# A change to a kernel

A Trainium2 kernel in raw Bass. Each change is traced through the code before it is run; then its result is given, and at the end why.

## The inputs

The reference program's inputs, by name, type and shape:

~~~text
L0_attn_x: float32 [2, 2048, 256]
L0_attn_Wq: float32 [256, 256]
L0_attn_Wk: float32 [256, 256]
L0_attn_Wv: float32 [256, 256]
L0_attn_Wo: float32 [256, 256]
L0_attn_Wqp: float32 [256, 256]
L0_attn_Wkp: float32 [256, 256]
L0_attn_lambda_raw: float32 [16]
L0_ffn_W1: float32 [8, 256, 512]
L0_ffn_b1: float32 [8, 512]
L0_ffn_W3: float32 [8, 256, 512]
L0_ffn_b3: float32 [8, 512]
L0_ffn_W2: float32 [8, 512, 256]
L0_ffn_b2: float32 [8, 256]
L0_ffn_Wg: float32 [256, 8]
L0_ffn_bg: float32 [8]
L0_ffn_Wf: float32 [256, 256]
L0_ffn_bf: float32 [256]
~~~

## The kernel

This version passes the check below. Parts that the changes do not touch are left out, as marked.

~~~python
from collections import namedtuple
from contextlib import ExitStack
import math
import numpy as np
import concourse.bass as bass
from concourse import mybir
F32 = mybir.dt.float32
F32R = mybir.dt.float32r
BF16 = mybir.dt.bfloat16
I32 = mybir.dt.int32
U32 = mybir.dt.uint32
ACT = mybir.ActivationFunctionType
ALU = mybir.AluOpType
AX = mybir.AxisListType
P = 128
B, S, D, H = 2, 2048, 256, 16
HD = D // H
T = B * S
DK = D // P
KINDS = 3
FEAT = KINDS * HD
DUO = 2
GROUPS = H // DUO
HALF = P // DUO
CH = 512
NCH = T // CH
TPC = CH // P
QUAD = 4
NQ = H // QUAD
QC = S // CH
VW = 32
NE, HID, TOPK = 8, 512, 2
# ... lines 33 to 45 left out
class Region:
    def __init__(self, first, size):
        self.next, self.last = first, first + size
    def place(self, size):
        at, self.next = self.next, self.next + -(-size // 32) * 32
        assert self.next <= self.last
        return at
# ... lines 53 to 65 left out
class Names:
    def __init__(self, nc, stack, stage):
        self.nc, self.stack, self.stage = nc, stack, stage
    def sem(self, name):
        return self.stack.enter_context(self.nc.semaphore(f"{self.stage}_{name}"))
    def sb(self, region, name, shape, dt=F32):
        size = math.prod(shape[1:]) * (2 if dt == BF16 else 4)
        return self.nc.alloc_sbuf_tensor_at(f"{self.stage}_{name}", shape, dt, offset=region.place(size))
    def ps(self, name, shape, dt=F32):
        return self.stack.enter_context(self.nc.psum_tensor(f"{self.stage}_{name}", shape, dt))
Features = namedtuple("Features", "ident s_vout s_out stored s_vp s_v s_qk s_amp s_norm s_ln last_waves last_features")
# ... lines 77 to 79 left out
def pipelined(eng, count, stages, body=2, unrolled=False):
# ... lines 81 to 83 left out
    if unrolled or loops < 2:
# ... lines 85 to 111 left out
BLOCKS = [TPC * (c + 1) for c in range(QC)]
FIRST = [sum(BLOCKS[:c]) for c in range(QC)]
STEPS = sum(BLOCKS)
QUADS = B * NQ
CHUNKS = QUADS * QC
QUAD_LOADS = 16 * (2 * DUO + 1)
MAX_TILES = [DUO * DUO * TPC * (c + 1) for c in range(QC)]
# ... lines 119 to 123 left out
SUMS = QUAD * CH // P
SWITCH, SEEN, PLACED, SETTLED, EAGER, TAIL, LAST_WAVES, LAST_FEATURES = 200, 200, 2200, 6000, 300, 6000, 6500, 5400
def chunk_of(s):
    return max(c for c in range(QC) if FIRST[c] <= s)
# ... lines 128 to 130 left out
def hidden_columns(s):
    return P * max(0, own_block(s))
def ends_chunk(s):
    return s + 1 in FIRST[1:] + [STEPS]
def units_of(s):
    return [(r, hidden_columns(s), CH) for r in range(DUO)]
UNITS = [(s, *unit) for s in range(STEPS) for unit in units_of(s)]
UNITS_TO = [sum(len(units_of(t)) for t in range(s + 1)) for s in range(STEPS)]
def units_done(step):
    return step // STEPS * len(UNITS) + UNITS_TO[step % STEPS]
def max_groups(n):
    return [(n, r, q, k) for r in range(DUO) for q in range(TPC) for k in range(n % QC + 1)]
# ... lines 143 to 148 stand in the diff
        n_ = Names(nc, stack, "att")
        self.queries, self.keys, self.loaded = quads.queries, quads.keys, quads.loaded
# ... lines 151 to 156 stand in the diff
        self.s_mt = n_.sem("max_tile_ready")
# ... lines 158 to 163 stand in the diff
    def make(self, pool):
        pool.memset(self.future[:, :], 0.0).then_inc(self.s_made, 1)
        pool.wait_ge(self.s_made, 1)
        pool.affine_select(out=self.future[:, CH - P:CH], in_=self.future[:, CH - P:CH], compare_op=ALU.is_ge, fill=MASKED, base=0,
                           pattern=[[-1, P]], channel_multiplier=1).then_inc(self.s_const, 1)
    def send(self, pe, bank, n, r, q, k, e):
        g, c = divmod(n, QC)
        if (r, q, e) == (0, 0, 0):
            pe.wait_ge(self.loaded[g % 2][c], QUAD_LOADS * (g // 2 + 1))
        width = CH if k < c else P * (q + 1)
        half = slice(HALF * e, HALF * e + FEAT)
        pe.matmul(bank[:, 0:width], self.queries[g % 2][half, c, r, P * q:P * q + P],
                  self.keys[g % 2][half, k, r, 0:width], start=True, stop=True).then_inc(self.s_mt, 1)
    def take(self, dve, bank, tile, n, r, q, k, e):
        c = n % QC
        dve.wait_ge(self.s_mt, tile + 1)
        width = CH if k < c else P * (q + 1)
        to = self.maxima[:, n % 2, (DUO * e + r) * TPC + q, k:k + 1]
        if k < c:
            dve.tensor_reduce(to, bank[:, 0:width], AX.X, ALU.max).then_inc(self.s_mr, 1)
        else:
            dve.tensor_tensor_reduce(out=bank[:, 0:width], in0=bank[:, 0:width], in1=self.future[:, CH - width:CH], scale=1.0,
                                     scalar=-NO_LIMIT, op0=ALU.add, op1=ALU.max, accum_out=to).then_inc(self.s_mr, 1)
        if tile + 1 == sum(MAX_TILES[m % QC] for m in range(n + 1)):
            dve.wait_ge(self.s_mr, tile + 1)
            if n >= 2:
# ... lines 190 to 195 stand in the diff
            if tile >= len(self.ring):
                pe.wait_ge(self.s_mr, tile - len(self.ring) + 1)
            self.send(pe, self.ring[tile % len(self.ring)], *self.early[tile])
    def take_early(self, dve):
        if self.taken == 0:
            dve.wait_ge(self.s_const, 1)
        for _ in range(DUO):
            tile, self.taken = self.taken, self.taken + 1
            self.take(dve, self.ring[tile % len(self.ring)], tile, *self.early[tile])
def prepare(nc, block, small, x, Wq, Wk, Wv, Wqp, Wkp, lambda_raw, q_parts, k_parts, v_rows, first_quad, maxima):
    with ExitStack() as stack:
        n = Names(nc, stack, "pre")
        early, late = Region(PROBS_AT, 48 * KB), Region(W1_AT, ATT_SMALL - W1_AT)
        ident = n.sb(small, "ident", [P, P])
# ... lines 210 to 255 left out
        s_absp = n.sem("abs_phase")
        s_wave = [n.sem("cosine_ready"), n.sem("sine_ready")]
        s_an = n.sem("amp_normed")
# ... lines 259 to 262 left out
        s_vout = n.sem("v_stored")
        CONSTS = 4
        WEIGHT_LOADS = 16 * (5 + GROUPS)
        Q, K = 0, 1
        STORED = 32
        HERE = P // (DUO * HD)
        rows_in = x.rearrange("b (c t p) d -> (b c) p t d", p=P, t=TPC)
        rows_v = v_rows.rearrange("(c t p) w -> c p t w", p=P, t=TPC)
        def make_waves(act, i, p):
            act.wait_ge(s_absp, i + 1)
            act.activation(waves[:, p, 0], waves[:, p, 0], ACT.Sin, bias=half_pi, scale=-PI_BELOW).then_inc(s_wave[0], 1)
            act.wait_ge(s_tanh, 2 * i + 2)
# ... lines 275 to 292 stand in the diff
            for w, src in enumerate((Wq, Wk, Wqp, Wkp)):
                sp.dma_start(raw_weights[:, w], src.rearrange("(k p) n -> p k n", p=P)).then_inc(s_w, 16)
            sp.dma_start(weight_v[:, :], Wv.rearrange("(k p) n -> p k n", p=P)).then_inc(s_w, 16)
            for duo in range(GROUPS):
                rows = slice(duo % HERE * DUO * HD, (duo % HERE + 1) * DUO * HD)
                sp.dma_start(lam[rows, duo // HERE:duo // HERE + 1],
                             lambda_raw[duo * DUO:(duo + 1) * DUO].rearrange("(o h) -> o h", o=1).to_broadcast([HD, DUO])).then_inc(s_w, 16)
            def load(i, p):
                if since(i, 2):
                    sp.wait_ge(s_xp, 2 * (i - 1))
                if since(i, 1):
# ... lines 304 to 307 left out
            def load_first_quad(i, p):
                if i < QC:
# ... lines 310 to 313 left out
            def store(i, kind, p):
# ... lines 315 to 319 left out
                for side, parts in enumerate((q_parts, k_parts)):
                    to = parts[:, kind].rearrange("n (c y) d r t -> n (y d r) c t", y=HERE)
                    sp.dma_start(at(to, i), tile[:, 2 * side:2 * side + 2]).then_inc(s_out[kind][p], 16)
# ... lines 323 to 334 left out
        def _(pe):
            pe.wait_ge(s_const, CONSTS)
            pe.wait_ge(s_w, WEIGHT_LOADS)
            def turn(i, p):
                pe.wait_ge(s_x[p], 16 * ((i >> 1) + 1))
                for k in range(DK):
                    if since(i, 1):
                        pe.wait_ge(s_v, 2 * i + (k - 1))
                    for t in range(TPC):
                        mm = pe.transpose(ps_a[k][:, t * P:(t + 1) * P], x_rows[:, p, t, k * P:(k + 1) * P], ident[:, :])
                    mm.then_inc(s_xp, 1)
            def project(i, weight, out, p, ready):
                for c in range(2):
# ... lines 348 to 352 left out
                    if i in EARLY_CHUNKS:
                        maxima.send_early(pe)
            def project_qk(i, p, side):
                if side == Q:
# ... lines 357 to 359 left out
                if side == K or since(i, 1):
                    pe.wait_ge(s_qk, 2 * i + side)
                if side == Q and since(i, 2):
                    pe.wait_ge(s_ln, 2 * i - 3)
                project(i, side, ps_q, p, s_qkp)
            def project_phase(i, p, side):
                if side == Q and since(i, 2):
                    pe.wait_ge(s_ln, 2 * (i - 1))
                if side == K or since(i, 1):
                    pe.wait_ge(s_tanh, 2 * i + side)
                project(i, 2 + side, ps_h, p, s_pp)
            def project_v(i, p):
                for half in range(2):
                    for t in range(2):
                        tokens = slice((2 * half + t) * P, (2 * half + t + 1) * P)
# ... lines 375 to 378 left out
            def sum_norm(i, p, side):
                if side == Q:
                    pe.wait_ge(s_sq, i + 1)
                    if isinstance(i, int) and i == 0:
                        pe.wait_ge(s_heads, 2)
                    pe.wait_ge(s_qk, min(2 * i + 4, 2 * NCH))
                    if since(i, 1):
                        pe.wait_ge(s_ln, 2 * i - 1)
                else:
                    pe.wait_ge(s_tanh, min(2 * i + 4, 2 * NCH) if isinstance(i, int) else 2 * i + 4)
                    if isinstance(i, int) and i == NCH - 1:
                        pe.wait_ge(s_ln, 2 * i)
                for c in range(2):
                    mm = pe.matmul((ps_q, ps_h)[side][:, c], heads_mean[:, :], amp_sq[:, 2 * side + c], start=True, stop=True)
                mm.then_inc(s_norm, 1)
            pipelined(pe, NCH, [
                (lambda i, p: project_qk(i, p, Q), 1),
# ... lines 396 to 405 stand in the diff
            act.activation(lam_tanh[:, :], lam[:, :], ACT.Tanh).then_inc(s_lam, 1)
            act.wait_ge(s_const, CONSTS)
            def phases(i, p, side):
                act.wait_ge(s_pp, 2 * i + side + 1)
                if since(i, 2):
                    act.wait_ge(s_wave[1], i - 1)
                    act.wait_ge(s_absp, i - 1)
                act.activation(phase[:, p, 2 * side:2 * side + 2], ps_h[:, :], ACT.Tanh).then_inc(s_tanh, 1)
            def square(i, p):
                act.wait_ge(s_amp, i + 1)
                if since(i, 1):
# ... lines 417 to 419 left out
                act.wait_ge(s_abs, 2 * i + 2)
                act.activation(soft[:, :], soft[:, :], ACT.Exp, scale=-1.0).then_inc(s_exp, 1)
            def soft_log(i, p):
                act.wait_ge(s_exp, i + 1)
                act.activation(soft[:, :], soft[:, :], ACT.Ln, bias=one).then_inc(s_log, 1)
            def norm_log(i, p, side):
                act.wait_ge(s_norm, 2 * i + side + 1)
                if since(i, 1):
                    act.wait_ge(s_an, i)
                act.activation(rnorm[:, 2 * side:2 * side + 2], (ps_q, ps_h)[side][:, :], ACT.Ln, bias=amp_eps).then_inc(s_ln, 1)
            def norm_exp(i, p):
# ... lines 431 to 439 stand in the diff
                (lambda i, p: norm_log(i, p, Q), 2),
                (lambda i, p: norm_log(i, p, K), 2),
                (lambda i, p: norm_exp(i, p) if i == NCH - 1 else None, 2),
                (lambda i, p: make_waves(act, i, p) if i < NCH - 1 else None, 2)])
        @block.vector
        def _(dve):
            dve.wait_ge(s_w, WEIGHT_LOADS)
            dve.tensor_copy(weights[:, :].rearrange("p w k (c d h) -> p (w k c) d h", d=HD, h=DUO),
                            raw_weights[:, :].rearrange("p w k (c h d) -> p (w k c) d h", d=HD, h=DUO)).then_inc(s_ordered, 1)
            dve.wait_ge(s_const, CONSTS)
            dve.tensor_reduce(same_head[:, :].rearrange("p (q h) -> p q h", h=DUO),
                              ident[:, :].rearrange("p (q d h) -> p q h d", d=HD, h=DUO), AX.X, ALU.add).then_inc(s_heads, 1)
# ... lines 452 to 469 left out
            def keep_v(i, p):
                for half in range(2):
                    dve.wait_ge(s_vp, 2 * i + half + 1)
                    if since(i, 1):
                        dve.wait_ge(s_vout, 16 * i)
                    dve.tensor_copy(v_sb[:, 2 * half:2 * half + 2, :, 0:HD].rearrange("p t h d -> p (t h) d"),
                                    ps_a[half][:, :].rearrange("p (t d) -> p t d", d=HD)).then_inc(s_v, 1)
            def keep_qk(i, p, side):
                dve.wait_ge(s_qkp, 2 * i + side + 1)
                if since(i, 2):
                    dve.wait_ge(s_out[0][p], STORED * (i >> 1))
# ... lines 481 to 486 stand in the diff
                absolute(dve, soft[:, mine], qk[:, p, mine]).then_inc(s_abs, 1)
            def amplitudes(i, p):
                dve.wait_ge(s_log, i + 1)
                if since(i, 2):
                    dve.wait_ge(s_an, i - 1)
                    dve.wait_ge(s_sq, i - 1)
                flat = "p c t -> p (c t)"
                dve.scalar_tensor_tensor(amp[:, p].rearrange(flat), qk[:, p].rearrange(flat), 0.0,
                                         soft[:, :].rearrange(flat), ALU.max, ALU.add).then_inc(s_amp, 1)
            def abs_phase(i, p):
                dve.wait_ge(s_tanh, 2 * i + 2)
                if since(i, 2):
                    dve.wait_ge(s_out[1][p], STORED * (i >> 1))
                absolute(dve, waves[:, p, 0], phase[:, p]).then_inc(s_absp, 1)
            def norm_amplitudes(i, p):
                dve.wait_ge(s_rn, i + 1)
                if since(i, 1):
                    dve.wait_ge(s_feat, 6 * i)
                dve.tensor_tensor(normed[:, :], amp[:, p], rnorm[:, :], ALU.mult).then_inc(s_an, 1)
# ... lines 506 to 529 stand in the diff
            pool.memset(consts[:, 1:2], AMP_EPS).then_inc(s_const, 1)
            pool.memset(consts[:, 2:3], 1.0).then_inc(s_const, 1)
            identity(pool, ident[:, :], s_const_made, s_const)
            maxima.make(pool)
        return Features(ident=ident, s_vout=s_vout, s_out=s_out, stored=STORED * NCH // 2, s_vp=s_vp, s_v=s_v, s_qk=s_qk,
                      s_amp=s_amp, s_norm=s_norm, s_ln=s_ln, last_waves=last_waves, last_features=last_features)
class Plan:
    def __init__(self):
        self.events = []
        self.free = dict(pe=0, dve=TAIL, act=TAIL, pool=0)
        self.mode = None
        self.groups = [group for n in range(CHUNKS) for group in max_groups(n)]
        self.unit = self.value = self.group = 0
        self.slots, self.turns, self.settling = [], [], []
# ... lines 544 to 551 stand in the diff
    def matmul(self, mode, ns, ready):
        if mode != self.mode:
            self.free["pe"] += SWITCH
        self.mode = mode
        return self.run("pe", ns, ready) + SEEN
    def unit_at(self, i):
        g, u = divmod(i, len(UNITS))
        s, r, first, last = UNITS[u]
        return g, s, u - (UNITS_TO[s - 1] if s else 0), last - first
    def steps_scored(self):
        g, s, u, _ = self.unit_at(self.unit)
        return g * STEPS + s
    def chunk_scored(self):
        g, s, _, _ = self.unit_at(min(self.unit, QUADS * len(UNITS) - 1))
        return g * QC + chunk_of(s)
    def slot_ready(self, count):
        return max([0] + self.slots[:len(self.slots) + count - SLOTS_PS][-count:])
    def scores_ready(self):
# ... lines 570 to 573 left out
        if s in FIRST and u == 0:
            n = g * QC + chunk_of(s)
            return max(ready, self.placed_at[n]) if n in self.placed_at else None
# ... lines 577 to 592 left out
    def values_ready(self):
        if self.value == QUADS * STEPS or self.value >= self.steps_scored():
            return None
        g, s = divmod(self.value, STEPS)
        ready = self.probs_ready(self.value)
        return max(ready, self.kept_at[g * QC + chunk_of(s) - 1]) if s in FIRST else ready
    def values(self):
        g, s = divmod(self.value, STEPS)
# ... lines 601 to 605 left out
        if ends_chunk(s):
            n = g * QC + chunk_of(s)
            self.kept_at[n] = self.run("dve", 620, self.summed_at[-1]) + SEEN // 2
            self.settling.append((self.kept_at[n] + SETTLED, n))
    def max_ready(self):
        if self.group == len(self.groups) or self.groups[self.group][0] > self.chunk_scored() + AHEAD:
            return None
        return self.slot_ready(DUO)
    def maxima(self):
        n, r, q, k = self.groups[self.group]
        ready = self.matmul("rows", max(190, 235 * (CH if k < n % QC else P * (q + 1)) // CH), self.max_ready())
        for e in range(DUO):
            self.slots.append(self.run("dve", 610 if k < n % QC else 270 + 130 * (q + 1), ready) + SEEN // 2)
            self.events.append(("max", n, r, q, k, e))
        self.group += 1
        if self.group == len(self.groups) or self.groups[self.group][0] != n:
            self.negated_at[n] = self.run("dve", 250, 0) + SEEN // 2
            self.turns.append(n)
    def turn_ready(self):
        return max(self.slot_ready(1), self.negated_at[self.turns[0]]) if self.turns else None
    def turn(self):
        ready = self.matmul("all", 300, self.turn_ready())
        n = self.turns.pop(0)
        self.slots.append(self.run("dve", 280, ready) + SEEN // 2)
        self.placed_at[n] = self.run("pool", 500, self.slots[-1]) + PLACED
        self.events.append(("turn_max", n))
    def invert(self):
        n = self.settling.pop(0)[1]
        self.run("dve", 260, 0)
        self.events.append(("invert", n))
    def made(self):
        left = 0
        while self.value < QUADS * STEPS or self.turns or self.group < len(self.groups):
# ... lines 639 to 642 left out
            scores, values, maxima, turn = self.scores_ready(), self.values_ready(), self.max_ready(), self.turn_ready()
# ... lines 644 to 649 left out
            if turn is not None and (turn <= now + EAGER or scores is None and values is None):
                self.turn()
            elif maxima is not None and maxima <= now + EAGER:
                self.maxima()
            elif values is not None and values <= now + 300 and ripe >= BATCH:
                left = BATCH - 1
                self.values()
            else:
                if scores is not None and values is not None and scores <= now + 1000:
                    values = None
                ready = [(max(at, now), i) for i, at in enumerate((scores, maxima, values, turn)) if at is not None]
                (self.scores, self.maxima, self.values, self.turn)[min(ready)[1]]()
        while self.settling:
# ... lines 663 to 670 stand in the diff
            counts[kind] += 1
            taken.append((kind, counts[kind]))
    return slots
class Quads:
    def __init__(self, nc, stack, q_parts, k_parts, v_rows):
        n_ = Names(nc, stack, "att")
        self.queries, self.keys, self.values = [], [], []
        for i, at in enumerate((EVEN, ODD)):
            quad = Region(at, 40 * KB)
            self.queries.append(n_.sb(quad, f"queries{i}", [P, QC, DUO, CH], F32R))
            self.keys.append(n_.sb(quad, f"keys{i}", [P, QC, DUO, CH], F32R))
            self.values.append(n_.sb(quad, f"values{i}", [P, S // P, QUAD * VW]))
        self.loaded = [[n_.sem(f"q_k_v_loaded{i}_{c}") for c in range(QC)] for i in range(2)]
# ... lines 684 to 686 left out
    def load(self, sp, g, c):
        row, arrived = g // NQ * QC + c, self.loaded[g % 2][c]
        for tile, rows in ((self.queries, self.rows_q), (self.keys, self.rows_k)):
            for e in range(DUO):
                sp.dma_start(tile[g % 2][HALF * e:HALF * e + FEAT, c].rearrange("f r t -> f (r t)").bitcast(F32),
                             rows[row, DUO * (g % NQ) + e]).then_inc(arrived, 16)
        sp.dma_start(self.values[g % 2][:, TPC * c:TPC * c + TPC],
                     self.rows_v[row, :, :, g % NQ * QUAD * VW:(g % NQ + 1) * QUAD * VW]).then_inc(arrived, 16)
def attend(nc, block, small, features, quads, highest, made, out_parts, inv_rows, first_weights, biases):
    plan = Plan().made()
    last_event = max(i for i, event in enumerate(plan) if event[0] == "values")
    late = [event[1] for event in plan[last_event:] if event[0] == "invert"]
    plan = [event for i, event in enumerate(plan) if i <= last_event or event[0] != "invert"]
    with ExitStack() as stack:
        n_ = Names(nc, stack, "att")
# ... lines 702 to 709 stand in the diff
        out_t = n_.sb(out_region, "out_t", [P, 2, CH])
        ps_m = highest.ring + [n_.ps("ps_m2", [P, CH])]
        ps_o = n_.ps("ps_o", [P, CH])
        ps_s = [n_.ps(f"ps_s{i}", [P, DUO, CH]) for i in range(SLOTS_S)]
        s_made = n_.sem("constants_begun")
        s_one = [n_.sem(f"ones_under_keys{i}") for i in range(2)]
        s_scores = n_.sem("scores_ready")
        s_exp = n_.sem("probs_ready")
# ... lines 718 to 725 stand in the diff
        s_bias = n_.sem("expert_biases_loaded")
        s_inv = n_.sem("inverse_ready")
        s_kept = [n_.sem(f"inverse_stored{i}") for i in range(2)]
        vacated = {"max": s_mr, "turn_max": s_row}
        def put_ones(eng, i):
            eng.wait_ge(s_made, 1)
            for e in range(DUO):
                row = HALF * e + FEAT
                eng.dma_start(keys[i][row:row + 1].rearrange("p c r t -> p (c r t)").bitcast(F32),
                              ones[0:QC * DUO * CH // (P // 2)]).then_inc(s_one[i], 16)
        def chunk_row(g, c):
            return g // NQ * QC + c
# ... lines 738 to 740 left out
        def _(sp):
            for g in range(1, QUADS + 1):
# ... lines 743 to 747 left out
                if g < QUADS:
                    for c in range(QC):
                        quads.load(sp, g, c)
                if g == 1:
                    for to, rows in first_weights:
                        sp.dma_start(to, rows).then_inc(s_expert, 16)
                if g == QUADS:
                    for to, rows in biases:
                        sp.dma_start(to, rows).then_inc(s_bias, 16)
        @block.tensor
        def _(pe):
            pe.wait_ge(features.s_v, 2 * NCH)
            slots = ring_slots(plan)
            def take():
                buffer, kind, count = slots.pop(0)
# ... lines 763 to 771 stand in the diff
                r, first, last = units_of(s)[u]
                if (g, s, u) == (0, 0, 0):
                    pe.wait_ge(features.s_ln, 2 * NCH)
                if s == 0 and u == 0 and g < 2:
                    pe.wait_ge(s_one[g], DUO * 16)
                if k == 0 and u == 0:
                    pe.wait_ge(s_m[c], 32 * (g + 1))
                unit = units_done(g * STEPS + s) - len(units_of(s)) + u
                if unit >= SLOTS_S:
                    pe.wait_ge(s_exp, unit - SLOTS_S + 1)
                for e in range(DUO):
                    half = slice(HALF * e, HALF * e + FEAT + 1)
                    mm = pe.matmul(score_tile(unit, first, last)[:, e],
                                   keys[g % 2][half, k // TPC, r, P * (k % TPC):P * (k % TPC) + P].bitcast(F32),
                                   queries[g % 2][half, c, r, first:last].bitcast(F32), start=True, stop=True)
                mm.then_inc(s_scores, 1)
            def sum_values(g, s):
# ... lines 789 to 792 left out
                if own_block(s) >= 0:
                    pe.wait_ge(s_masked, (g * QC + c) * TPC + own_block(s) + 1)
                else:
                    pe.wait_ge(s_exp, units_done(step))
                if k == 0 and step > 0:
                    pe.wait_ge(s_oc, g * QC + c)
                for e in range(DUO):
                    for r in range(DUO):
                        h = DUO * e + r
                        mm = pe.matmul(ps_o[VW * h:VW * h + VW, skip:CH], values[g % 2][:, k, VW * h:VW * h + VW],
                                       probs[:, step % PROBS, DUO * r + e, skip:CH],
                                       start=(k == 0), stop=(k == BLOCKS[c] - 1))
                mm.then_inc(s_pv, 1)
            for event, *what in plan:
                if event == "scores":
                    scores(*what)
                elif event == "values":
                    sum_values(*what)
# ... lines 811 to 817 stand in the diff
            act.wait_ge(features.s_vp, 2 * NCH)
            act.wait_ge(features.s_norm, 2 * NCH)
            act.wait_ge(features.s_amp, NCH)
            for step in range(QUADS * STEPS):
                if step == LATE_STEP:
                    features.last_waves(act)
                s = step % STEPS
                if step >= PROBS:
                    act.wait_ge(s_pv, step - PROBS + 1)
                for u, (r, first, last) in enumerate(units_of(s)):
                    unit = units_done(step) - len(units_of(s)) + u
                    act.wait_ge(s_scores, unit + 1)
                    act.activation(probs[:, step % PROBS, DUO * r:DUO * r + DUO, first:last], score_tile(unit, first, last),
                                   ACT.Exp, scale=SCALE).then_inc(s_exp, 1)
# ... lines 832 to 842 stand in the diff
                    dve.wait_ge(s_pv, g * STEPS + s + 1)
                    if n >= 2:
                        dve.wait_ge(s_store[n % 2], 32 * (n // 2))
                    dve.tensor_copy(out_t[:, n % 2], ps_o[:, :]).then_inc(s_oc, 1)
            def invert(n):
                dve.wait_ge(s_store[n % 2], 32 * (n // 2 + 1))
                if n >= 2:
                    dve.wait_ge(s_kept[n % 2], 16 * (n // 2))
                dve.reciprocal(inverse[:, n % 2], sums[:, n % 2]).then_inc(s_inv, 1)
            tile = DUO * EARLY_GROUPS
            for event, *what in plan:
                if event == "max":
# ... lines 855 to 861 stand in the diff
                        features.last_features(dve)
                elif event == "invert":
                    invert(*what)
        def last_inverses(dve):
            for n in late:
                dve.wait_ge(s_store[n % 2], 32 * (n // 2 + 1))
                if n >= 2:
                    dve.wait_ge(s_kept[n % 2], 16 * (n // 2))
                dve.reciprocal(inverse[:, n % 2], sums[:, n % 2]).then_inc(s_inv, 1)
        @block.gpsimd
        def _(pool):
# ... lines 873 to 885 stand in the diff
                    pool.wait_ge(s_exp, units_done(step))
                    pool.sem_inc(s_own, 1)
                    own = probs[:, step % PROBS, :, P * own_block(s):P * own_block(s) + P]
                    pool.affine_select(out=own, in_=own, compare_op=ALU.is_ge, fill=0.0, base=0,
                                       pattern=[[0, QUAD], [1, P]], channel_multiplier=-1).then_inc(s_masked, 1)
            def store(g, s):
                if ends_chunk(s):
                    c = chunk_of(s)
                    n = g * QC + c
                    pool.wait_ge(s_oc, n + 1)
                    if n >= 2:
                        pool.wait_ge(s_inv, n - 1)
                    pool.dma_start(sums[:, n % 2], out_t[HD:P:VW, n % 2]).then_inc(s_store[n % 2], 16)
                    pool.dma_start(out_parts[chunk_row(g, c), g % NQ], out_t[:, n % 2]).then_inc(s_store[n % 2], 16)
            def store_inverse(n):
                g, c = divmod(n, QC)
                pool.wait_ge(s_inv, n + 1)
# ... lines 903 to 909 stand in the diff
                    store(*what)
                elif event == "invert":
                    store_inverse(*what)
        def store_last_inverses(pool):
            for n in late:
                g, c = divmod(n, QC)
                pool.wait_ge(s_inv, n + 1)
                pool.dma_start(inv_rows[chunk_row(g, c), g % NQ].rearrange("h (x j) -> (h x) j", j=SUMS), inverse[:, n % 2]).then_inc(s_kept[n % 2], 16)
        return Attended(s_store=s_store, s_kept=s_kept, s_pv=s_pv, s_expert=s_expert, s_bias=s_bias,
                      first_loads=16 * len(first_weights), bias_loads=16 * len(biases),
                      last_inverses=last_inverses, store_last_inverses=store_last_inverses)
# ... lines 921 to 958 left out
def turn_rows(pe, out, rows, ident):
    for t in range(TPC):
        for k in range(DK):
            mm = pe.transpose(out[:, k, t * P:(t + 1) * P], rows[:, t, k * P:(k + 1) * P], ident)
# ... lines 963 to 975 left out
        self.before = n.sb(small, "before", [P, P], BF16)
# ... lines 977 to 1000 left out
def route(nc, block, small, features, attended, made, x, out_parts, inv_rows, later, bf, keep, sorted_rows):
    x1, weight, tile_expert, tile_in, tile_number, wo, wg, bias_g, w2, bias_f = keep
    with ExitStack() as stack:
        n = Names(nc, stack, "route")
        ident = features.ident
# ... lines 1006 to 1013 left out
        before, ones, eps, number = made.before, made.ones, made.eps, made.number
# ... lines 1015 to 1023 left out
        place = n.sb(small, "place", [P, TPC, NE])
# ... lines 1025 to 1064 left out
        def _(sp):
            for i in range(NCH):
# ... lines 1067 to 1069 left out
                last_quad = ((i // QC + 1) * NQ - 1) * QC + i % QC
                sp.wait_ge(attended.s_store[last_quad % 2], 32 * (last_quad // 2 + 1))
                sp.wait_ge(attended.s_kept[last_quad % 2], 16 * (last_quad // 2 + 1))
                for k in range(DK):
                    quads = slice(k * NQ // DK, (k + 1) * NQ // DK)
# ... lines 1075 to 1085 left out
                while i >= 1 and len(later) > loads * (NCH - 1 - i) // (NCH - 1):
                    sp.dma_start(*later.pop(0)).then_inc(s_last, 16)
# ... lines 1088 to 1095 left out
        def _(pe):
# ... lines 1097 to 1103 left out
            def turn_x1(i, p):
# ... lines 1105 to 1107 left out
                turn_rows(pe, ps_n, x1[:, i * TPC:i * TPC + TPC, 0:D], ident[:, :]).then_inc(s_np, 1)
# ... lines 1109 to 1146 left out
        def _(dve):
# ... lines 1148 to 1177 left out
            def choose(i, p):
                mine = slice(i * TPC, i * TPC + TPC)
# ... lines 1180 to 1183 left out
                for r in range(TOPK):
                    left = (gates, rest)[r]
                    top = weight[:, r, mine]
                    chosen = x1[:, mine, FIRST_EXPERT] if r == 0 else col[:, :]
# ... lines 1188 to 1195 left out
            def give_places(i, p):
                mine = slice(i * TPC, i * TPC + TPC)
                dve.wait_ge(s_count, i + 1)
                step(dve.tensor_tensor(place[:, :], ps_c[:, 0:TPC], per_expert(reached[:, :]), ALU.add))
                step(dve.tensor_tensor(reached[:, :], reached[:, :], ps_c[:, TPC], ALU.add))
                step(dve.tensor_tensor(picked[:, :], hot[:, p], place[:, :].rearrange("p (o t) e -> p o t e", o=1).to_broadcast([P, TOPK, TPC, NE]),
                                       ALU.mult))
                step(dve.tensor_reduce(chosen_place[:, :], picked[:, :], AX.X, ALU.add))
                dve.tensor_copy(places[:, :, mine], chosen_place[:, :]).then_inc(s_place, 1)
# ... lines 1205 to 1246 left out
def experts(nc, block, features, attended, routed, keep, sorted_rows, expert_rows):
    x1, tile_expert, tile_in, tile_number, w1, w3, w2, bias1, bias3, bias2, bias_f = keep
    with ExitStack() as stack:
        n = Names(nc, stack, "exp")
        ident = features.ident
        small, wide = Region(X_AT, 8 * KB), Region(EVEN + 24 * KB, 16 * KB)
# ... lines 1253 to 1304 left out
        def _(pe):
            pe.wait_ge(routed.s_tables, 1)
            pe.wait_ge(routed.s_last, routed.last_loads)
            def turn_in(s, p):
# ... lines 1309 to 1311 left out
                for k in range(DK):
                    mm = pe.transpose(ps_x[:, k], rows[:, p, k * P:(k + 1) * P], ident[:, :])
# ... lines 1314 to 1324 left out
            def turn_hidden(s, p):
# ... lines 1326 to 1328 left out
                for k in range(HK):
                    mm = pe.transpose(ps_t[:, k], hidden[:, p % 2, k * P:(k + 1) * P], ident[:, :])
# ... lines 1331 to 1416 left out
def finish(nc, block, features, routed, mixed_rows, Wf, x1, weight, expert_rows, out):
    with ExitStack() as stack:
        n = Names(nc, stack, "fin")
        ident, eps = features.ident, routed.eps
# ... lines 1421 to 1429 left out
        ps_m = n.ps("ps_m", [P, DK, CH])
# ... lines 1431 to 1437 left out
        s_mt = n.sem("mixed_t_ready")
# ... lines 1439 to 1465 left out
        def _(pe):
            pe.wait_ge(s_w, 16)
            def turn(i, p):
                pe.wait_ge(s_mix, i * TPC + TPC)
                if since(i, 1):
                    pe.wait_ge(s_mt, i)
                turn_rows(pe, ps_m, mixed[:, p], ident[:, :]).then_inc(s_mp, 1)
            def project(i, p):
                pe.wait_ge(s_mt, i + 1)
# ... lines 1475 to 1477 left out
            pipelined(pe, NCH, [(turn, 0), (project, 1)])
        @block.scalar
        def _(act):
# ... lines 1481 to 1493 left out
            def keep_mixed(i, p):
# ... lines 1495 to 1497 left out
                act.copy(mixed_t[:, p], ps_m[:, :]).then_inc(s_mt, 1)
# ... lines 1499 to 1518 left out
def program(nc, x, Wq, Wk, Wv, Wo, Wqp, Wkp, lambda_raw, W1, b1, W3, b3, W2, b2, Wg, bg, Wf, bf, out):
# ... lines 1520 to 1524 left out
    inv_rows = scratch("inv_rows", [NCH, NQ, QUAD, CH])
    sorted_rows = scratch("sorted_rows", [(NE * REGION_TILES + 1) * P, ROW])
    expert_rows = scratch("expert_rows", [TOPK * T + SLOT_TILES * P, D])
    with ExitStack() as stack:
        block = stack.enter_context(nc.Block())
        n = Names(nc, stack, "keep")
        small = Region(SMALL, SMALL_SIZE)
# ... lines 1532 to 1550 left out
        highest = Maxima(nc, attention, att_small, quads)
        features = prepare(nc, block, small, x, Wq, Wk, Wv, Wqp, Wkp, lambda_raw, q_parts, k_parts, v_rows,
                           lambda sp, c: quads.load(sp, 0, c), highest)
        made = RouteConstants(nc, stack, small)
        attended = attend(nc, block, att_small, features, quads, highest, made, out_parts, inv_rows, first_weights, biases[:2])
        attention.close()
        routed = route(nc, block, small, features, attended, made, x, out_parts, inv_rows, weight_blocks(w2, W2) + biases[2:], bf,
                       (x1, weight, tile_expert, tile_in, tile_number, wo, wg, bias_g, w2, bias_f), sorted_rows)
        mixed_rows = experts(nc, block, features, attended, routed,
                             (x1, tile_expert, tile_in, tile_number, w1, w3, w2, bias1, bias3, bias2, bias_f),
                             sorted_rows, expert_rows)
        finish(nc, block, features, routed, mixed_rows, Wf, x1, weight, expert_rows, out)
# ... lines 1563 to 1580 left out
~~~

## The check

Each version is built for the chip and then run in the instruction-level simulator with its race detector on. The run must end, and the outputs must be finite and agree with the reference within bounds. A version can fail by a data race, a semaphore race, a deadlock, NaN or inf, wrong values, a read of memory that it has not written, or a refusal by the build. The simulator fills memory that was never written with NaN and refuses most reads of bytes that still belong to an earlier tile.

## Change 1, to the kernel above

~~~diff
--- before.py
+++ after.py
@@ -143,6 +143,7 @@
 EARLY_CHUNKS = range(NCH // 2, NCH)
 EARLY_TURNS = 8
 EARLY_GROUPS = len(EARLY_CHUNKS) * EARLY_TURNS
+EARLY_ROWS = 2
 LATE_STEP = 4
 class Maxima:
     def __init__(self, nc, stack, small, quads):
@@ -151,6 +152,7 @@
         self.future = n_.sb(small, "future", [P, CH])
         self.maxima = n_.sb(small, "maxima", [P, 2, QUAD * TPC, QC])
         self.neg_max = n_.sb(small, "neg_max", [P, 2, QUAD * TPC])
+        self.max_row = n_.sb(small, "max_row", [QUAD * TPC, 2, P])
         self.ring = [n_.ps(f"ps_m{i}", [P, CH]) for i in range(2)]
         self.s_made = n_.sem("future_begun")
         self.s_const = n_.sem("future_ready")
@@ -158,6 +160,8 @@
         self.s_mr = n_.sem("max_tile_read")
         self.s_neg = n_.sem("neg_max_ready")
         self.s_turn = n_.sem("max_turned")
+        self.s_row = n_.sem("max_row_ready")
+        self.s_placed = [n_.sem(f"max_row_placed{c}") for c in range(QC)]
         groups = [group for n in range(CHUNKS) for group in max_groups(n)]
         self.early = [(*group, e) for group in groups[:EARLY_GROUPS] for e in range(DUO)]
         self.sent = self.taken = 0
@@ -190,6 +194,28 @@
                 dve.wait_ge(self.s_turn, n - 1)
             dve.tensor_reduce(self.neg_max[:, n % 2], self.maxima[:, n % 2, :, 0:c + 1], AX.X, ALU.max,
                               negate=True).then_inc(self.s_neg, 1)
+    def turn(self, pe, bank, n, ident):
+        pe.wait_ge(self.s_neg, n + 1)
+        pe.transpose(bank[0:QUAD * TPC, 0:P], self.neg_max[:, n % 2], ident[:, :]).then_inc(self.s_turn, 1)
+    def keep_row(self, dve, bank, n):
+        dve.wait_ge(self.s_turn, n + 1)
+        if n >= 2:
+            dve.wait_ge(self.s_placed[(n - 2) % QC], 32 * ((n - 2) // QC + 1))
+        dve.tensor_copy(self.max_row[:, n % 2], bank[0:QUAD * TPC, 0:P]).then_inc(self.s_row, 1)
+    def place(self, pool, n):
+        g, c = divmod(n, QC)
+        pool.wait_ge(self.s_row, n + 1)
+        for e in range(DUO):
+            row = HALF * e + FEAT
+            pool.dma_start(self.queries[g % 2][row:row + 1, c].rearrange("p r t -> p (r t)").bitcast(F32),
+                           self.max_row[DUO * TPC * e:DUO * TPC * (e + 1), n % 2]).then_inc(self.s_placed[c], 16)
+    def turn_early(self, pe, ident):
+        pe.wait_ge(self.s_mr, DUO * EARLY_GROUPS)
+        for n in range(EARLY_ROWS):
+            self.turn(pe, self.ring[n], n, ident)
+    def keep_early(self, dve):
+        for n in range(EARLY_ROWS):
+            self.keep_row(dve, self.ring[n], n)
     def send_early(self, pe):
         for _ in range(DUO):
             tile, self.sent = self.sent, self.sent + 1
@@ -275,18 +301,22 @@
             if since(i, 2):
                 act.wait_ge(s_out[2][p], STORED * (i >> 1))
             act.activation(waves[:, p, 1], phase[:, p], ACT.Sin, scale=PI_BELOW).then_inc(s_wave[1], 1)
-        def features(dve, i, p, f):
+        def query_features(dve, i, p, f):
             dve.wait_ge(s_an, i + 1)
             dve.wait_ge(s_wave[f], i + 1)
             for c in range(2):
                 dve.scalar_tensor_tensor(waves[:, p, f, c], normed[:, c], lam_scale[:, c:c + 1], waves[:, p, f, c],
                                          ALU.mult, ALU.mult).then_inc(s_feat, 1)
+        def key_features(dve, i, p, f):
+            dve.wait_ge(s_an, i + 1)
+            dve.wait_ge(s_wave[f], i + 1)
             dve.tensor_tensor(waves[:, p, f, 2:4], normed[:, 2:4], waves[:, p, f, 2:4], ALU.mult).then_inc(s_feat, 1)
         def last_waves(act):
             make_waves(act, NCH - 1, (NCH - 1) % 2)
         def last_features(dve):
             for f in range(2):
-                features(dve, NCH - 1, (NCH - 1) % 2, f)
+                query_features(dve, NCH - 1, (NCH - 1) % 2, f)
+                key_features(dve, NCH - 1, (NCH - 1) % 2, f)
         @block.sync
         def _(sp):
             sp.dma_start(x_rows[:, 0], rows_in[0]).then_inc(s_x[0], 16)
@@ -396,10 +426,11 @@
                 (lambda i, p: project_phase(i, p, Q), 1),
                 (lambda i, p: project_qk(i, p, K), 1),
                 (lambda i, p: project_phase(i, p, K), 1),
+                (project_v, 1),
                 (lambda i, p: sum_norm(i, p, Q), 2),
-                (project_v, 1),
+                (turn, 0),
                 (lambda i, p: sum_norm(i, p, K), 2),
-                (turn, 0)], unrolled=True)
+                (lambda i, p: maxima.turn_early(pe, ident) if i == NCH - 1 else None, 1)], unrolled=True)
         @block.scalar
         def _(act):
             act.wait_ge(s_w, WEIGHT_LOADS)
@@ -431,9 +462,9 @@
                 act.wait_ge(s_ln, 2 * i + 2)
                 act.activation(rnorm[:, :], rnorm[:, :], ACT.Exp, scale=-0.5).then_inc(s_rn, 1)
             pipelined(act, NCH, [
+                (lambda i, p: norm_exp(i, p) if i < NCH - 1 else None, 3),
                 (lambda i, p: phases(i, p, Q), 1),
                 (square, 2),
-                (lambda i, p: norm_exp(i, p) if i < NCH - 1 else None, 3),
                 (soft_exp, 1),
                 (lambda i, p: phases(i, p, K), 1),
                 (soft_log, 1),
@@ -481,6 +512,8 @@
                     dve.wait_ge(s_amp, i - 1)
                 mine = slice(2 * side, 2 * side + 2)
                 dve.tensor_copy(qk[:, p, mine], ps_q[:, :]).then_inc(s_qk, 1)
+            def take_absolute(i, p, side):
+                mine = slice(2 * side, 2 * side + 2)
                 dve.wait_ge(s_qk, 2 * i + side + 1)
                 if since(i, 1):
                     dve.wait_ge(s_amp, i)
@@ -506,24 +539,32 @@
             def take_early(i, p):
                 if i in EARLY_CHUNKS:
                     maxima.take_early(dve)
+            def turn_early(i, p):
+                if i == NCH - 1:
+                    maxima.keep_early(dve)
             pipelined(dve, NCH, [
+                (amplitudes, 2),
                 (take_early, 1),
                 (lambda i, p: keep_qk(i, p, Q), 1),
                 (take_early, 1),
-                (abs_phase, 2),
+                (lambda i, p: take_absolute(i, p, Q), 1),
                 (take_early, 1),
                 (norm_amplitudes, 3),
                 (take_early, 1),
-                (lambda i, p: features(dve, i, p, 0) if i < NCH - 1 else None, 3),
+                (lambda i, p: query_features(dve, i, p, 0) if i < NCH - 1 else None, 3),
                 (take_early, 1),
                 (lambda i, p: keep_qk(i, p, K), 1),
                 (take_early, 1),
+                (lambda i, p: take_absolute(i, p, K), 1),
+                (lambda i, p: key_features(dve, i, p, 0) if i < NCH - 1 else None, 3),
                 (take_early, 1),
+                (abs_phase, 2),
                 (take_early, 1),
+                (lambda i, p: query_features(dve, i, p, 1) if i < NCH - 1 else None, 3),
                 (keep_v, 1),
-                (amplitudes, 1),
+                (lambda i, p: key_features(dve, i, p, 1) if i < NCH - 1 else None, 3),
                 (keep_x, 0),
-                (lambda i, p: features(dve, i, p, 1) if i < NCH - 1 else None, 3)])
+                (turn_early, 1)])
         @block.gpsimd
         def _(pool):
             pool.memset(consts[:, 0:1], math.pi / 2).then_inc(s_const, 1)
@@ -544,8 +585,7 @@
         self.exp_at, self.masked_at, self.summed_at = [], {}, []
         self.kept_at, self.negated_at, self.placed_at = {-1: 0}, {}, {}
         self.group = EARLY_GROUPS
-        self.turns = list(range(self.groups[EARLY_GROUPS][0]))
-        self.negated_at = {n: 0 for n in self.turns}
+        self.placed_at = {n: 0 for n in range(EARLY_ROWS)}
     def run(self, engine, ns, ready):
         self.free[engine] = max(self.free[engine], ready) + ns
         return self.free[engine]
@@ -663,8 +703,8 @@
             self.invert()
         return self.events
 def ring_slots(plan):
-    counts = {"max": DUO * EARLY_GROUPS, "turn_max": 0}
-    taken, slots = [("max", counts["max"] - 1), ("max", counts["max"]), (None, 0)], []
+    counts = {"max": DUO * EARLY_GROUPS, "turn_max": EARLY_ROWS}
+    taken, slots = [("turn_max", n + 1) for n in range(EARLY_ROWS)] + [(None, 0)], []
     for kind, *_ in plan:
         if kind in counts:
             slots.append((len(taken) % SLOTS_PS, *taken[-SLOTS_PS]))
@@ -702,8 +742,7 @@
         out_region = Region(OUT_AT - 128, 4 * KB + 128)
         ident, queries, keys, values, s_qkv = features.ident, quads.queries, quads.keys, quads.values, quads.loaded
         probs = n_.sb(Region(PROBS_AT, 48 * KB), "probs", [P, PROBS, QUAD, CH])
-        neg_max, s_mt, s_mr, s_neg, s_turn = highest.neg_max, highest.s_mt, highest.s_mr, highest.s_neg, highest.s_turn
-        max_row = n_.sb(small, "max_row", [QUAD * TPC, 2, P])
+        s_mr, s_row, s_m = highest.s_mr, highest.s_row, highest.s_placed
         ones = n_.sb(small, "ones", [P, P // 2])
         sums = n_.sb(small, "sums", [P, 2, SUMS])
         inverse = n_.sb(out_region, "inverse", [P, 2, SUMS])
@@ -718,8 +757,6 @@
         s_own = n_.sem("own_block_seen")
         s_masked = n_.sem("probs_masked")
         s_pv = n_.sem("values_summed")
-        s_row = n_.sem("max_row_ready")
-        s_m = [n_.sem(f"max_row_placed{c}") for c in range(QC)]
         s_oc = n_.sem("out_copied")
         s_store = [n_.sem(f"out_stored{i}") for i in range(2)]
         s_expert = n_.sem("first_weights_loaded")
@@ -763,9 +800,6 @@
                 if kind is not None:
                     pe.wait_ge(vacated[kind], count)
                 return ps_m[buffer]
-            def turn_max(n):
-                pe.wait_ge(s_neg, n + 1)
-                pe.transpose(take()[0:QUAD * TPC, 0:P], neg_max[:, n % 2], ident[:, :]).then_inc(s_turn, 1)
             def scores(g, s, u):
                 c = chunk_of(s)
                 k = s - FIRST[c]
@@ -811,7 +845,7 @@
                 elif event == "max":
                     highest.send(pe, take(), *what)
                 elif event == "turn_max":
-                    turn_max(*what)
+                    highest.turn(pe, take(), *what, ident)
         @block.scalar
         def _(act):
             act.wait_ge(features.s_vout, 16 * NCH)
@@ -832,11 +866,6 @@
         @block.vector
         def _(dve):
             slots = ring_slots(plan)
-            def keep_row(n, buf):
-                dve.wait_ge(s_turn, n + 1)
-                if n >= 2:
-                    dve.wait_ge(s_m[(n - 2) % QC], 32 * ((n - 2) // QC + 1))
-                dve.tensor_copy(max_row[:, n % 2], buf[0:QUAD * TPC, 0:P]).then_inc(s_row, 1)
             def keep_out(g, s):
                 if ends_chunk(s):
                     n = g * QC + chunk_of(s)
@@ -855,7 +884,7 @@
                     highest.take(dve, ps_m[slots.pop(0)[0]], tile, *what)
                     tile += 1
                 elif event == "turn_max":
-                    keep_row(*what, ps_m[slots.pop(0)[0]])
+                    highest.keep_row(dve, ps_m[slots.pop(0)[0]], *what)
                 elif event == "values":
                     keep_out(*what)
                     if tuple(what) == (0, LATE_STEP - 1):
@@ -873,13 +902,8 @@
             pool.memset(ones[:, :], 1.0).then_inc(s_made, 1)
             put_ones(pool, 0)
             made.make(pool)
-            def place_max(n):
-                g, c = divmod(n, QC)
-                pool.wait_ge(s_row, n + 1)
-                for e in range(DUO):
-                    row = HALF * e + FEAT
-                    pool.dma_start(queries[g % 2][row:row + 1, c].rearrange("p r t -> p (r t)").bitcast(F32),
-                                   max_row[DUO * TPC * e:DUO * TPC * (e + 1), n % 2]).then_inc(s_m[c], 16)
+            for n in range(EARLY_ROWS):
+                highest.place(pool, n)
             def mask(g, s, u):
                 if own_block(s) >= 0 and u == len(units_of(s)) - 1:
                     step = g * STEPS + s
@@ -903,7 +927,7 @@
                 pool.dma_start(inv_rows[chunk_row(g, c), g % NQ].rearrange("h (x j) -> (h x) j", j=SUMS), inverse[:, n % 2]).then_inc(s_kept[n % 2], 16)
             for event, *what in plan:
                 if event == "turn_max":
-                    place_max(*what)
+                    highest.place(pool, *what)
                 elif event == "scores":
                     mask(*what)
                 elif event == "values":
~~~

### Trace

**Step 1. The diff, hunk by hunk.**
- `EARLY_ROWS = 2` is new. `Maxima` gains `max_row` (1024 B per partition), `s_row` and `s_placed`.
- `turn`, `keep_row`, `place`, `turn_early` and `keep_early` are new. The early pair uses banks `ring[0]` and `ring[1]`.
- `features` splits into `query_features` (2 increments of `s_feat`) and `key_features` (1).
- PE list: `project_v` moves before `sum_norm` Q, `turn` before `sum_norm` K, and `turn_early` comes last.
- ACT list: `norm_exp` moves to the front.
- DVE: `take_absolute` leaves `keep_qk`, `amplitudes` goes from lag 1 to lag 2, `abs_phase` moves later, and `keep_early` ends the list.
- `Plan` starts with rows 0 and 1 placed. `ring_slots` starts from `turn_max` tiles.
- `attend` drops its own `max_row`, `s_row`, `s_m`, `turn_max`, `keep_row` and `place_max`. Pool places rows 0 and 1 before its plan loop.

**Step 2. Are rows 0 and 1 complete by the early turn?**
`EARLY_GROUPS` = 4·8 = 32 groups, 64 tiles. Chunks 0 and 1 hold 8 and 16 groups, ending at tiles 16 and 48. `take` issues both `neg_max` reductions by tile 47, so `s_neg` reaches 2. The remaining 16 tiles belong to n=2, which has 48 tiles and ends at 96, so no third reduction falls in the early part. The old `Plan` computed `turns` as range(2), which matches `EARLY_ROWS`.

**Step 3. Ring banks.**
`turn_early` waits `s_mr >= 64`, so DVE has finished both banks before PE writes them. Each transpose waits `s_neg >= n + 1`. `keep_row` waits `s_turn >= n + 1`; PE may write `ring[1]` while DVE reads `ring[0]`, and those are different banks. In `attend`, `taken` is `[("turn_max",1),("turn_max",2),(None,0)]`. Three entries and `ps_m` of three give buffers 0, 1, 2: buffer 0 waits `s_row >= 1`, buffer 1 `s_row >= 2`, buffer 2 nothing. Buffer 2 was also the third use without a ring wait before, behind `s_v >= 16`, and `s_v` is incremented by `keep_v` after its PSUM reads. The event for n=2 records count 3, which its `keep_row` produces.

**Step 4. `neg_max` and `max_row` reuse.**
The n=2 reduction waits `s_turn >= 1`, met by turn 0; n=3 waits 2. `keep_row(2)` waits `s_placed[0] >= 32`, supplied by the two DMAs of `place(0)`. n=3 waits `s_placed[1] >= 32`. The full 16 per DMA is counted, which is what the Trainium skill requires before data counts as landed. Could n=4 increments meet that wait? `place(4)` needs `s_row >= 5`, after `keep_row(2)`, so not.

**Step 5. Placement DMA.**
Rows 48 and 112 of `queries[0]`, chunks 0 and 1, receive [8,128] = 1024 floats each. PE's early maxima read only rows 0–47 and 64–111. The write follows loads, maxima and turn through `s_row`. Scores wait `s_m[c] >= 32*(g+1)`, and `s_m` is now `highest.s_placed`. Chunk 0 gets exactly 32 in quad 0. Pool reaches `place(0)` after `put_ones` and `made.make`; the body of the latter is left out, but it was already before every Pool placement.

**Step 6. Space.**
`Maxima` and `attend` both take `att_small`. `max_row` was the first tile `attend` placed there and is now the last of `Maxima`, so its offset and those of `ones` and `sums` stay. It is now written during `prepare`; `late` ends at `ATT_SMALL` and `early` is the probs region. Other regions of `prepare` are left out.

**Step 7. DVE takes against PE sends, trip j (5 to 8).**
There are eight `take_early` entries in the new list, counted through `abs_phase`, and eight sends (4 projects × 2). Send m needs take m−1.
- Take 1 follows `amplitudes(j-2)`, which needs `soft_log(j-2)` from ACT trip j−1.
- Take 3 follows `take_absolute` Q, which needs `s_amp >= j-1`, just issued at the head of the trip.
- Take 4 follows `norm_amplitudes(j-3)`, which needs `norm_exp(j-3)`, first on ACT, which needs `norm_log` K(j−3) from trip j−1.
- Take 5 needs `s_wave[0] >= j-2`, made at ACT trip j−1.
- Take 7 follows `take_absolute` K and `key_features` f=0, whose inputs are ready by then.
- Take 8 follows `abs_phase(j-2)`, needing `phases` K(j−2) from trip j−1.
The order never closes a cycle.

**Step 8. ACT in trip j.**
`phases` Q(j−1) waits `s_absp >= j-2`, from DVE trip j−1. `square(j-2)` waits `s_amp >= j-1`, at the DVE head of trip j. `soft_exp(j-1)` waits both absolutes; these need `project_qk` K, which does not need `phases` K. `make_waves(j-2)` waits `abs_phase(j-2)` of the same trip, which needs nothing later from ACT.

**Step 9. Does PE's new order close a cycle?**
`turn(j)` waits `s_v` up to 2j, i.e. `keep_v(j-1)`. Before it DVE runs `query_features` f=1 for j−3, with waves from trip j−1, and needs no `sum_norm` K(j−2). `project_v(j-1)` already precedes `turn` on PE. `sum_norm` K(j−2) therefore waits for a DVE stage that is independent of it. For j=1, `keep_v(0)` needs only `project_v(0)`.

**Step 10. Buffers with moved stages.**
`soft` has one copy: `take_absolute(i)` waits `s_amp >= i`, so `amplitudes(i-1)` has read it. `qk[:, p]`: `keep_qk(i)` waits `s_amp >= i-1`. `amp[:, p]` keeps its `s_an` and `s_sq` waits, at i−1. `rnorm`: `norm_log(i)` waits `s_an >= i`. `normed` waits `s_feat >= 6 * i`; the split still gives (2+1)·2 = 6 in the order f0 query, f0 key, f1 query, f1 key, so any threshold of 3 or 6 keeps its meaning. The `store` waits are left out.

**Step 11. The tail.**
Trip 8: PE ends with `sum_norm` K(6), which waits `s_tanh` 16 (`phases` K(7)), then `turn_early`. DVE ends with `keep_early`, after all 64 takes. In trip 9 `amplitudes(7)` releases `square(7)` and then `sum_norm` Q(7), which PE reaches only after `turn_early`; DVE does not need it earlier. `norm_exp(7)` stays at lag 2, `norm_amplitudes(7)` runs in trip 10. `last_features` calls both new functions for chunk 7.

**Step 12. Names.**
`s_mt`, `s_neg` and `s_turn` are no longer bound in `attend`. No printed line there uses them; left-out lines 743–747 cannot be checked. The DVE call's maximum lag is still 3, so its trip count is the old one; the new integer test `i == NCH - 1` resembles those already there.

**Step 13. Weighing.**
No printed line yields a fault. The riskiest new access is the early transpose into `ring[n]`, closed by `pe.wait_ge(self.s_mr, DUO * EARLY_GROUPS)` before it and `("turn_max", n + 1)` after it. Residual risk lies in a cycle through left-out SP stages. The forecast is a pass.

Verdict before the run: it passes the check (chance of passing: 86 in 100).

### Result

The version passed the check. It also gave the right result on a Trainium2 chip.

## Why change 1 passed

A near version deadlocked:

~~~text
DeadlockException: Deadlock detected!
simulate(): machine quiescent with 7 timeline(s) still parked — deadlock:
  Core 0: DVE waits for PE, PE waits for ACT, ACT waits for DVE.
  The program has branches, so an instruction said to be still to come may never run.
  Core 0: DVE is stuck at I-1499 (TensorCopy, kernel.py:204): att_max_turned (Sem113) is 0 and must be >= 1. PE I-788 (Matmult, kernel.py:199) would add 1, but comes 7 instructions after I-779, where PE is stuck; 31 more instructions would add to it.
[cut]
~~~

From that version to this one:

~~~diff
--- before.py
+++ after.py
@@ -430,6 +430,6 @@
                 (lambda i, p: sum_norm(i, p, Q), 2),
                 (turn, 0),
-                (lambda i, p: sum_norm(i, p, K), 2)], unrolled=True)
-            maxima.turn_early(pe, ident)
+                (lambda i, p: sum_norm(i, p, K), 2),
+                (lambda i, p: maxima.turn_early(pe, ident) if i == NCH - 1 else None, 1)], unrolled=True)
         @block.scalar
         def _(act):
~~~

The easy place to break is the end of trip 8. DVE's list ends with `(turn_early, 1)`, which runs `keep_early` for chunk 7 and waits `dve.wait_ge(self.s_turn, n + 1)`. Only after it does trip 9 begin with `(amplitudes, 2)` for chunk 7.

PE must therefore turn rows 0 and 1 before anything that needs `amplitudes(7)`. The line `(lambda i, p: maxima.turn_early(pe, ident) if i == NCH - 1 else None, 1)` puts the turn at the end of PE's trip 8, after `sum_norm` K(6) and before `sum_norm` Q(7).

In the near version `maxima.turn_early(pe, ident)` stood after the whole `pipelined` call, behind trip 9. PE then stops in `sum_norm` Q(7), likely at `pe.wait_ge(s_sq, i + 1)` with value 8. ACT's `square(7)` waits `s_amp >= 8`, and DVE has not issued `amplitudes(7)` because it is parked on the turn. The message shows this ring: DVE waits for PE, PE for ACT, ACT for DVE, with `att_max_turned` 0 where 1 is needed. Which waits hold PE and ACT is derived from the code; the printed part of the message names PE's stop only by its number, I-779, and ACT only as an engine.

The rule comes from the code's blocking waits and each engine's list order, and the message confirms it.

The trace in hindsight. The forecast was right. Step 11 decided it: PE's turn ends trip 8, `amplitudes(7)` opens DVE's trip 9, and `sum_norm` Q(7) comes after `turn_early`. Steps 7 to 9 support it; their lags and the eight takes recount correctly, as does step 11's `s_tanh` value 16.

Step 13 named the write into `ring[n]` as the riskiest access, while the near version broke on the stage position that step 11 had traced. Steps 3, 5, 6, 10 and 12 rested partly on left-out lines: the banks of `prepare`, `made.make`, its SBUF regions, the `store` waits, and lines naming the removed aliases. The pass settles those doubts for the simulator, as does the right result for the chip run; step 13's doubt about an SP cycle is settled too.

To carry over. When a handoff between two engines is added at the end of their software-pipelined stage lists, check in the draining trips that the producer's stage stands before every producer wait that depends on what the consumer issues after its own wait.
